# A change to a kernel

A Trainium2 kernel in raw Bass. Each change is traced through the code before it is run; then its result is given, and at the end why.

## The inputs

The reference program's inputs, by name, type and shape:

~~~text
L0_attn_hidden_states: float32 [4, 512, 512]
L0_attn_q_weight: float32 [512, 512]
L0_attn_q_scale: float32 [512]
L0_attn_k_weight: float32 [128, 512]
L0_attn_k_scale: float32 [128]
L0_attn_v_weight: float32 [128, 512]
L0_attn_v_scale: float32 [128]
L0_attn_o_weight: float32 [512, 512]
L0_attn_o_scale: float32 [512]
L0_ffn_w1: float32 [1792, 512]
L0_ffn_mean_w1: float32 [1792, 512]
L0_ffn_w2: float32 [512, 1792]
L0_ffn_mean_w2: float32 [512, 1792]
L0_ffn_w3: float32 [1792, 512]
L0_ffn_mean_w3: float32 [1792, 512]
~~~

## The kernel

This version passes the check below. Parts that the changes do not touch are left out, as marked.

~~~python
import numpy as np
import concourse.bass as bass
from concourse import mybir
from contextlib import ExitStack
FP32 = mybir.dt.float32
FP32R = mybir.dt.float32r
BF16 = mybir.dt.bfloat16
I32 = mybir.dt.int32
I8 = mybir.dt.int8
ALU = mybir.AluOpType
ACT = mybir.ActivationFunctionType
AX = mybir.AxisListType
P = 128
BATCH, SEQ, HID = 4, 512, 512
HEADS, KV_HEADS = 32, 8
HEAD_DIM = HID // HEADS
REP = HEADS // KV_HEADS
GROUPS = BATCH * KV_HEADS
INTER = 1792
KT = HID // P
# ... lines 21 to 27 stand in the diff
FLT_MAX = float(np.finfo(np.float32).max)
GUARD = 1e6
SHIFT_MAX = 3e38
ROWS = 3 * HEAD_DIM
# ... lines 32 to 34 left out
RING3 = (4, 5, 7)
ITEMS = (KTILE, QT, VTILE, QT + 1, QT + 2, QT + 3)
# ... lines 37 to 55 stand in the diff
def positive(eng, sem, value):
    if not isinstance(value, int) or value > 0:
        eng.wait_ge(sem, value)
# ... lines 59 to 65 stand in the diff
    def link(self, ins):
        ins.then_inc(self.sem, 1)
        self.k += 1
        self.eng.wait_ge(self.sem, self.base + self.k)
# ... lines 70 to 75 left out
def decoder_layer(nc, x, q_w, q_s, k_w, k_s, v_w, v_s, o_w, o_s, w1, m1, w2, m2, w3, m3, out):
# ... lines 77 to 79 left out
    def sems(name, n):
        return [sem(f"{name}{i}") for i in range(n)]
    def region(scope):
        return lambda name, shape, dt=FP32: scope.enter_context(nc.sbuf_tensor(name, shape, dt))
# ... lines 84 to 91 left out
    half = keep("minus_half", [P, NT])
    ones = keep("ones", [P, P])
    signs_o = keep("signs_o", [P, KT, HID], FP32R)
    fac_row = keep("fac_row", [P, 2, KT, P])
    sums = keep("sums", [P, P])
    dtot = keep("dtot", [P, 3])
# ... lines 98 to 105 stand in the diff
    q_slot = [mid(f"q_slot{s}", [P, 2, SEQ], FP32R) for s in range(4)]
    k_slot = [mid(f"k_slot{s}", [P, SEQ], FP32R) for s in range(4)]
    v_slot = [mid(f"v_slot{s}", [P, TT, 32]) for s in range(V_SLOTS)]
    nmx = [mid(f"nmx{s}", [P, REP * TT]) for s in range(2)]
    shift = [mid(f"shift{s}", [REP * TT, 2, P], FP32R) for s in range(2)]
    u_sb = [mid(f"u_sb{s}", [P, SEQ]) for s in range(2)]
    with ExitStack() as scope:
        sb = region(scope)
# ... lines 114 to 120 stand in the diff
        signs = sb("signs_qkv", [P, KT, BIT_IN], FP32R)
        scl = sb("scl", [P, WTILES])
        wstat = sb("wstat", [P, 6, WTILES])
# ... lines 124 to 155 left out
    with ExitStack() as scope:
        sb = region(scope)
        sb("below_sgn", [P, 2144])
        sgn = sb("sgn", [P, IT, 3, HID], I8)
    with ExitStack() as scope:
# ... lines 161 to 164 left out
        res = sb("res", [P, TT, HID])
    psum = ctx.enter_context(nc.psum_tensor("psum", [P, 8, 512], FP32))
# ... lines 167 to 173 stand in the diff
    wstat_ok = sem("wstat_ok")
    oscale_ok = sem("oscale_ok")
    sgn_ok = sem("sgn_ok")
    sgnT_ok = sem("sgnT_ok")
    signs_ok = sem("signs_ok")
# ... lines 179 to 187 left out
    xl_ok = sem("xl_ok")
# ... lines 189 to 194 left out
    yg_ok = sem("yg_ok")
    qh_ok = sem("qh_ok")
    ql_ok = sem("ql_ok")
    part_out = sems("part_out", Q_RING)
    vT_mm = sem("vT_mm")
    v_ok = sem("v_ok")
    slot_in = sems("slot_in", 4)
    slot_init = sem("slot_init")
    first_in = sem("first_in")
# ... lines 204 to 209 left out
    shift_in = sems("shift_in", 4)
    t_mm = sem("t_mm")
    exp_ok = sem("exp_ok")
# ... lines 213 to 219 stand in the diff
    sums_in = sem("sums_in")
    rec_out = sem("rec_out")
# ... lines 222 to 244 left out
    m_in = sems("m_in", RING)
# ... lines 246 to 257 left out
    hl_ok = sem("hl_ok")
    d_mm = sem("d_mm")
# ... lines 260 to 270 stand in the diff
    LAST_G = GROUPS - 1
# ... lines 272 to 282 stand in the diff
        return (6, 7, 6, 7)[n] if isinstance(b, int) else (6, 7, GATE, UP)[n]
    block = ctx.enter_context(nc.Block())
    SLOT_LOADS = 4 * 16
    STORES = 3 * 16
    def loaded(g):
        return SLOT_LOADS * (g // 4 + 1) + (FIRST_LOADS - SLOT_LOADS if g % 4 == 0 else 0)
    def stored(b, i):
        return STORES * ((5 * b + i) // Q_RING + 1)
    def first_heads(eng, part, jj, done):
        src = (q_hi, q_hi, q_lo)[part][1]
        for h in range(2):
# ... lines 294 to 304 stand in the diff
                          q_dram[g, 2 * h:2 * h + 2].rearrange("j r t -> r j t")).then_inc(done, 16)
            eng.dma_start(k_slot[s][HALF * h:HALF * h + ROWS].bitcast(FP32), k_dram[g]).then_inc(done, 16)
    def beside(g, kt):
        b, at = g // KV_HEADS + 1, 4 * (g % KV_HEADS) + kt
        if b == BATCH:
            return ("project", PROJECT_AT.index(at)) if at in PROJECT_AT else None
        at -= LATER[b]
        if XT_AT <= at < XT_AT + KT:
            return "xT", b, at - XT_AT
# ... lines 314 to 321 left out
        for kt in range(TT):
# ... lines 323 to 333 left out
    def ring_free(eng, user):
# ... lines 335 to 338 left out
        if kind == "max":
            eng.wait_ge(sh_lo, which[0] + 1)
        elif kind == "score":
            eng.wait_ge(exp_ok, score_number(*which) + 1)
        elif kind == "xT":
            eng.wait_ge(xe_ok, 4 * (which[0] - 1) + which[1] + 1)
        elif kind == "item" and which[2] == 0:
            eng.wait_ge(y0_ok, NI * (which[0] - 1) + which[1] + 1)
        elif kind == "item":
            eng.wait_ge(yq_ok, NI * which[0] + which[1] + 1)
        elif kind == "project":
            eng.wait_ge(oy_ok, which[0] + 1)
        else:
            eng.wait_ge(v_ok, which[0] + 1)
    @block.sync
    def _(sp):
        def load_tokens(b, t0, tiles):
            sp.dma_start(xn[:, t0:t0 + tiles, :], x[b].rearrange("(t p) c -> p t c", p=P)[:, t0:t0 + tiles, :]
                         ).then_inc(x_in[b], 16)
        def store_item(b, i):
# ... lines 359 to 365 stand in the diff
                return q_dram[g:g + 2, :, r:r + HEAD_DIM, :].rearrange("g j d t -> (g j) d t")
            sp.wait_ge(qh_ok, c + 1)
            sp.dma_start(place((0, HEAD_DIM)[i == 0]), hi).then_inc(part_out[c % Q_RING], 16)
            sp.dma_start(place((HEAD_DIM, 2 * HEAD_DIM)[i == 0]), hi).then_inc(part_out[c % Q_RING], 16)
            sp.wait_ge(ql_ok, c + 1)
            sp.dma_start(place((2 * HEAD_DIM, 0)[i == 0]), lo).then_inc(part_out[c % Q_RING], 16)
        def group_stored(g):
# ... lines 373 to 391 stand in the diff
        def load_shift(g, s):
            for part, ready in enumerate((sh_hi, sh_lo)):
                r = ROWS + part
                sp.wait_ge(ready, g + 1)
                sp.dma_start(q_slot[s][r:P:HALF].bitcast(FP32).rearrange("h j (t c) -> h (j t) c", c=P),
                             shift[s % 2][:, part, :].bitcast(FP32)).then_inc(shift_in[s], 16)
        def store_values(g, s):
            sp.wait_ge(u_ok, g + 1)
            sp.dma_start(u_dram.rearrange("b k r c t -> (b k r c) t")[bass.ds(P * g, P)], u_sb[s % 2][:]
                         ).then_inc(u_out[s % 2], 16)
# ... lines 402 to 412 stand in the diff
                sp.dma_start(sums[2 * REP * TT * k:2 * REP * TT * (k + 1)],
                             u_dram[bass.ds(b, 1), k, :, HEAD_DIM, :].rearrange("o r (q t) -> (o r) q t", q=TT)
                             ).then_inc(sums_in, 16)
        def load_residual(b, t0, tiles):
            sp.dma_start(x1[:, t0:t0 + tiles, :], x[bass.ds(b, 1)].rearrange("o (t p) c -> (o p) t c", p=P)[:, t0:t0 + tiles, :]
                         ).then_inc(x_again, 16)
        def load_weighted(b, kt):
            sp.dma_start(an[:, kt, :], u_dram[bass.ds(b, 1), kt].rearrange("o r c t -> (o r) c t")[:, 0:HEAD_DIM, :]
# ... lines 421 to 426 left out
        def store_reciprocals(b):
            sp.wait_ge(rec_ok, b + 1)
            settle(sp)
            sp.dma_start(rec_dram[bass.ds(b, 1)].rearrange("o h (q t) -> (o h q) t", q=TT), sums[:]).then_inc(rec_out, 16)
        def spread_reciprocals(b, kt):
            heads = rec_dram[bass.ds(b, 1), 2 * REP * kt:2 * REP * (kt + 1), :].rearrange("o h t -> (o h) t")
            sp.dma_start(al[:, kt, :].bitcast(FP32), heads.unsqueeze(1).to_broadcast([2 * REP, HEAD_DIM, SEQ])
                         ).then_inc(an_in, 16)
        def load_reciprocals(b):
            store_reciprocals(b)
            sp.wait_ge(rec_out, 16 * (b + 1))
# ... lines 438 to 451 stand in the diff
            if g < LAST_G:
                load_shift(g + 1, (s + 1) % 4)
            if g + 3 < GROUPS:
                positive(sp, t_mm, 16 * g)
                group_stored(g + 3)
                load_group(sp, g + 3, (s + 3) % 4, slot_in[(s + 3) % 4])
            if g > 0:
# ... lines 459 to 479 stand in the diff
                    sp.wait_ge(u_out[p], 16 * KV_HEADS // 2)
                load_sums(0)
            if b == BATCH - 2 and at == SLICES - 4:
                store_reciprocals(0)
                sp.wait_ge(v_ok, BATCH)
# ... lines 485 to 488 left out
            if b == BATCH - 1 and at == 0:
# ... lines 490 to 493 left out
            if b == BATCH - 1 and at == 4:
                for kt in range(1, KT):
                    spread_reciprocals(0, kt)
# ... lines 497 to 506 stand in the diff
        store_values(LAST_G, 3)
        def store_residual(b):
            sp.wait_ge(x1_ok, 4 * (b + 1))
            settle(sp)
            sp.dma_start(x1_dram[bass.ds(4 * b, 4)].rearrange("t p c -> p t c"), x1[:]).then_inc(x1_out, 16)
        for e in range(RING, IT):
            sp.wait_ge(wT_mm, 3 * (e - RING + 1))
            load_tile(e, stage[e % RING], (m1, m3, m2), m_in[e % RING])
        store_residual(0)
        for p in range(2):
            sp.wait_ge(u_out[p], 16 * GROUPS // 2)
        def finish_batch(b):
# ... lines 519 to 521 left out
            sp.dma_start(res[:], x1_dram[bass.ds(4 * b, TT)].rearrange("t p c -> p t c")).then_inc(res_in, 16)
# ... lines 523 to 547 left out
    def _(pool):
# ... lines 549 to 552 left out
        pool.wait_ge(const_ok, 2)
        nc.gpsimd.tensor_copy(ident16[:], ident[:]).then_inc(const_ok, 1)
# ... lines 555 to 561 stand in the diff
            pool.wait_ge(stat_ch, 9 * (b + 1))
            c = slice(TT * b, TT * (b + 1))
            nc.gpsimd.tensor_tensor(rstd[:, c], ve[:, c], half[:, c], ALU.pow).then_inc(rstd_ok, 1)
        token_factor(0)
        pool.wait_ge(rstd_ok, 1)
        for s in range(4):
            for h in range(2):
                nc.gpsimd.memset(k_slot[s][HALF * h + 32:HALF * h + HALF].bitcast(FP32), 1.0).then_inc(slot_init, 1)
        pool.wait_ge(slot_init, 8)
        for s in range(V_SLOTS):
            nc.gpsimd.memset(v_slot[s][:, :, HEAD_DIM:], 1.0).then_inc(slot_init, 1)
        def fill_values(g):
            nc.gpsimd.tensor_copy(v_slot[g % V_SLOTS][:, :, 0:HEAD_DIM], v_sb[:, g, :, :]).then_inc(vs_ok, 1)
        def norm_tokens(b, t):
            n = TT * b + t
            if t == 0:
                token_factor(b)
                pool.wait_ge(rstd_ok, b + 1)
            nc.gpsimd.tensor_scalar(xn[:, t, :], xn[:, t, :], mv[:, n, 0:1], rstd[:, n:n + 1],
                                    ALU.subtract, ALU.mult).then_inc(xn_ok, 1)
        pool.wait_ge(slot_init, 8 + V_SLOTS)
        def split_tokens(b, kt):
# ... lines 584 to 590 left out
            nc.gpsimd.tensor_tensor(lo, raw, hi.bitcast(FP32), ALU.subtract).then_inc(xl_ok, 1)
        def guard_item(b, i):
# ... lines 593 to 597 left out
            else:
                pool.wait_ge(ql_ok, 5 * b + (-1, 0, 1, 2, None, 3)[i])
            nc.gpsimd.tensor_scalar(alt, y, GUARD, -GUARD, ALU.min, ALU.max).then_inc(mask_ok, 1)
            nc.gpsimd.tensor_scalar(mask, y, wstat[:, 4, m:m + 1], 0.0, ALU.mult, ALU.is_equal).then_inc(mask_ok, 1)
        def split_item(b, i):
            c, n = 5 * b + STORED.index(i), NI * b + i
            pool.wait_ge(yg_ok, n + 1)
            if c >= Q_RING:
                pool.wait_ge(part_out[c % Q_RING], STORES * (c // Q_RING))
            if Q_RING <= c < Q_RING + 2:
                pool.wait_ge(slot_in[0], FIRST_LOADS)
                pool.wait_ge(first_in, FIRST_POOL)
            nc.gpsimd.tensor_copy(q_hi[c % Q_RING][:], g_alt[n % 2][:]).then_inc(qh_ok, 1)
# ... lines 611 to 638 stand in the diff
            nc.gpsimd.tensor_tensor(an[:, kt, :], an[:, kt, :], al[:, kt, :].bitcast(FP32), ALU.mult).then_inc(aT_ok, 1)
        def lo_attended_here(kt):
            pool.wait_ge(ah_ok, kt + 1)
            nc.gpsimd.tensor_tensor(al[:, kt, :], an[:, kt, :], ah[:, kt, :].bitcast(FP32), ALU.subtract).then_inc(al_ok, 1)
# ... lines 643 to 657 left out
        def pool_slice(g, kt):
            b, at = g // KV_HEADS, 4 * (g % KV_HEADS) + kt
            if 4 * g + kt == 3:
                split_item(0, 5)
            if kt == 3 and g + 2 < GROUPS:
                positive(pool, pv_mm, 4 * g)
                if (g + 2) % KV_HEADS == 0:
                    pool.wait_ge(v_ok, (g + 2) // KV_HEADS + 1)
# ... lines 666 to 668 left out
            if b + 1 < BATCH:
                now = at - LATER[b + 1]
# ... lines 671 to 692 left out
        def norm_factor(b):
            pool.wait_ge(ve2_ok, b + 1)
            nc.gpsimd.tensor_tensor(rstd2[:], ve2[:], half[:, 0:TT], ALU.pow).then_inc(rstd2_ok, 1)
# ... lines 696 to 713 left out
    def _(act):
        act.nop(nofuse=True).then_inc(silu_ok, CREDIT)
        def load_weight(src, t0, tiles, done):
            act.dma_start(w_nat[:, t0:t0 + tiles, :], src.rearrange("(t p) c -> p t c", p=P)).then_inc(done, 16)
        load_weight(k_w, KTILE, 1, w_in[0])
        load_weight(v_w, VTILE, 1, w_in[0])
        def magnitude(m):
            nc.scalar.activation(w_sgn[:, m, :], w_nat[:, m, :], ACT.Abs, accum_out=wstat[:, 0, m:m + 1]).then_inc(abs_ok, 1)
        def sign_tile(m):
            nc.scalar.activation(w_sgn[:, m, :], w_nat[:, m, :], ACT.Sign, scale=wstat[:, 2, m:m + 1]).then_inc(sgn_ok, 1)
        def signs_out(m):
            n = SIGN_ORDER.index(m)
            act.wait_ge(sgnT_ok, n + 1)
            dst = signs[:, :, m * P:(m + 1) * P] if m < OT else signs_o[:, :, (m - OT) * P:(m - OT + 1) * P]
            src = BANK[SIGN_BANK[n % 2]].bitcast(BF16)[:, 0:HID].rearrange("p (t c) -> p t c", c=P)
            nc.scalar.activation(dst, src, ACT.Copy).then_inc(signs_ok, 1)
        def scale_item(b, i, bank, half=None):
            n = NI * b + i
            c = slice(0, SEQ) if half is None else slice(HSEQ * half, HSEQ * (half + 1))
            if half == 0:
                act.wait_ge(q0_mm, NI * (b - 1) + i + 1)
            else:
                act.wait_ge(q_mm, n + 1)
            positive(act, yg_ok, n + 1 - Y_RING)
            nc.scalar.activation(yq[n % 2][:, c], BANK[bank][:, c], ACT.Copy, scale=wstat[:, 3, ITEMS[i]:ITEMS[i] + 1]
                                 ).then_inc(y0_ok if half == 0 else yq_ok, 1)
        def hi_item(i):
            act.wait_ge(yg_ok, i + 1)
            nc.scalar.activation(q_hi[STORED.index(i)][:], g_alt[i % 2][:], ACT.Copy).then_inc(qh_ok, 1)
        def values_out(b, bank):
            act.wait_ge(vT_mm, b + 1)
            nc.scalar.activation(v_sb[:, KV_HEADS * b:KV_HEADS * (b + 1), :, :],
                                 BANK[bank].rearrange("p (t h d) -> p h t d", t=TT, d=HEAD_DIM), ACT.Copy).then_inc(v_ok, 1)
# ... lines 747 to 790 stand in the diff
            nc.scalar.activation(fac_row[:, a, :, :].rearrange("p t c -> p (t c)"), BANK[FAC_BANK[a]], ACT.Copy).then_inc(fac_ok, 1)
        scale_item(0, 5, 5)
        def beside_out(user):
            kind, b, *which = user
            bank = ring_bank(user)
            if kind == "xT":
                kt = which[0]
                act.wait_ge(xT_ok, 4 * b + kt + 1)
                nc.scalar.activation(xn[:, :, kt * P:(kt + 1) * P], BANK[bank].rearrange("p (t c) -> p t c", c=P),
# ... lines 800 to 812 left out
        def act_slice(g, kt):
            for j in J_ORDER:
# ... lines 815 to 819 left out
                nc.scalar.activation(probs[kt][:, j, :], BANK[ring_bank(("score", g, kt, j))], ACT.Exp,
                                     scale=HEAD_DIM ** -0.5).then_inc(exp_ok, 1)
            if kt == 0 and g > 0:
                copy_u(g - 1)
            k = 4 * g + kt - SLICES * (BATCH - 1) - ATTENDED_AT - 1
            if 0 <= k < KT:
                hi_attended(0, k)
            for e in range(IT):
# ... lines 828 to 836 stand in the diff
            if g >= 2:
                act.wait_ge(u_out[g % 2], 16 * (g // 2))
            nc.scalar.activation(u_sb[g % 2][:], BANK[6], ACT.Copy).then_inc(u_ok, 1)
        for g in range(GROUPS):
# ... lines 841 to 843 left out
        def weights_out(e):
            for k, dst in enumerate((w1T, w3T, w2T)):
                act.wait_ge(wT_mm, 3 * e + k + 1)
                nc.scalar.activation(dst[:, e, :], BANK[3 * (e % 2) + k], ACT.Copy).then_inc(wT_ok, 1)
        for p in range(2):
            act.wait_ge(u_out[p], 16 * GROUPS // 2)
# ... lines 850 to 888 left out
    def _(dve):
# ... lines 890 to 894 left out
        def token_stats(b, t):
            if b == 0:
                dve.wait_ge(x0_in[t], 16)
            elif t == 0:
                dve.wait_ge(x_in[b], 32)
            v.bn_stats(stats[:, TT * b + t, :], xn[:, t, :]).then_inc(stat_ch, 1)
        def token_means(b):
# ... lines 902 to 905 left out
            c = slice(TT * b, TT * (b + 1))
            v.tensor_scalar(ve[:, c], mv[:, c, 1], EPS, None, ALU.add).then_inc(stat_ch, 1)
# ... lines 908 to 914 stand in the diff
            chain.link(v.tensor_tensor(wstat[:, 5, c], wstat[:, 1, c], scl[:, c], ALU.mult))
            chain.link(v.tensor_scalar(wstat[:, 0, c], wstat[:, 5, c], 0.0, 0.0, ALU.mult, ALU.is_equal))
            v.tensor_scalar(wstat[:, 4, c], wstat[:, 0, c], -1.0, 1.0, ALU.mult, ALU.add)
            v.tensor_scalar(wstat[:, 3, c], wstat[:, 5, c], -FLT_MAX, FLT_MAX, ALU.max, ALU.min).then_inc(oscale_ok, 1)
        for t in range(TT):
            token_stats(0, t)
        token_means(0)
        weight_scales(0)
# ... lines 923 to 931 stand in the diff
            if n < 3:
                dve.wait_ge(mask0_ok, 2 * n + 2)
# ... lines 934 to 937 left out
        def guard(i):
            y, alt, mask, m = yq[i % 2][:], g_alt[i % 2][:], g_mask[i % 2][:], ITEMS[i]
            dve.wait_ge(yq_ok, i + 1)
            if i >= 2:
                dve.wait_ge(ql_ok, 1)
            v.tensor_scalar(alt, y, GUARD, -GUARD, ALU.min, ALU.max).then_inc(mask0_ok, 1)
            v.tensor_scalar(mask, y, wstat[:, 4, m:m + 1], 0.0, ALU.mult, ALU.is_equal).then_inc(mask0_ok, 1)
            select_item(0, i)
        def lo_item(i):
            c = STORED.index(i)
            dve.wait_ge(qh_ok, c + 1)
            v.tensor_tensor(q_lo[c % Q_RING][:], g_alt[i % 2][:], q_hi[c % Q_RING][:].bitcast(FP32), ALU.subtract).then_inc(ql_ok, 1)
        for kt in range(KT):
# ... lines 951 to 963 stand in the diff
            pair = psum[:, 2 * jj:2 * jj + 2, :]
            column = nmx[g % 2][:].rearrange("p (h j t) -> p h j t", h=2, j=2)[:, :, jj, q]
            v.tensor_reduce(column, pair, AX.X, ALU.max, negate=True).then_inc(s_max, 1)
        def split_shift(g):
# ... lines 968 to 970 left out
            src = BANK[ring_bank(("max", g))][0:REP * TT, 0:P]
            v.tensor_scalar(shift[g % 2][:, 0, :], src, -SHIFT_MAX, SHIFT_MAX, ALU.max, ALU.min).then_inc(sh_hi, 1)
            dve.wait_ge(sh_hi, g + 1)
            v.scalar_tensor_tensor(shift[g % 2][:, 1, :], src, -SHIFT_MAX, shift[g % 2][:, 0, :].bitcast(FP32),
                                   ALU.max, ALU.subtract).then_inc(sh_lo, 1)
# ... lines 976 to 982 left out
        def lo_attended(b, kt):
            dve.wait_ge(ah_ok, 4 * b + kt + 1)
            v.tensor_tensor(al[:, kt, :], an[:, kt, :], ah[:, kt, :].bitcast(FP32), ALU.subtract).then_inc(al_ok, 1)
# ... lines 986 to 990 left out
        def scale_output(b, t, bank):
            dve.wait_ge(o_mm, 4 * b + t + 1)
            v.tensor_tensor(oy[:], BANK[bank], row[0], ALU.mult).then_inc(oy_ok, 1)
# ... lines 994 to 1016 left out
        def output_stats(t):
            dve.wait_ge(x1_ok, t + 1)
            c_chain.link(v.bn_stats(st2[:, t, :], x1[:, t, :]))
# ... lines 1020 to 1023 left out
        def second_norm(b, chain):
            settle(dve)
            for t in range(TT):
                last = v.bn_aggr(mv2[:, t, :], st2[:, t, :])
# ... lines 1028 to 1031 left out
            for t in range(TT):
                v.tensor_scalar(an[:, t, :], x1[:, t, :], mv2[:, t, 0:1], rstd2[:, t:t + 1],
                                ALU.subtract, ALU.mult).then_inc(xn2_ok, 1)
        per_batch = TT * 5 + 1
        c_chain = Chain(dve, c_ch)
        def weight_totals():
            dve.wait_ge(facc_ok, 3 * IT)
            v.tensor_reduce(dtot[:], dsum[:], AX.X, ALU.add).then_inc(dtot_ok, 1)
        def weight_means():
            dve.wait_ge(ctot_mm, 1)
            v.tensor_scalar(coeff[:], BANK[MEAN_BANK][:, 0:3], 1.0 / (INTER * HID), None, ALU.mult).then_inc(coeff_ok, 1)
        def dve_slice(g, kt):
            b, at = g // KV_HEADS, 4 * (g % KV_HEADS) + kt
            n = 8 * g + 2 * kt + S_AHEAD
            if b == BATCH - 1 and at - 1 in PROJECT_AT:
                t = PROJECT_AT.index(at - 1)
                if t == 0:
                    dve.wait_ge(fac_ok, 2)
                scale_output(0, t, ring_bank(("project", t)))
            for a in range(2):
# ... lines 1052 to 1061 stand in the diff
                        if at - LATER[b + 1] == ITEM_AT[i] + PRED_LAG:
                            select_item(b + 1, i)
# ... lines 1064 to 1067 left out
            if b == BATCH - 2 and at == INVERT_AT:
                invert_sums(0)
            if b == BATCH - 1:
                if at - 2 in PROJECT_AT:
                    select_output(PROJECT_AT.index(at - 2))
                if at - 4 in PROJECT_AT:
                    output_stats(PROJECT_AT.index(at - 4))
            if 4 * g + kt == TOTALS_SLICE:
                weight_totals()
            if 4 * g + kt == COEFF_SLICE:
# ... lines 1078 to 1094 stand in the diff
        for e in range(IT):
            slot = e % RING
            dve.wait_ge(m_in[slot], 48 * (e // RING + 1))
            for k in range(3):
                v.scalar_tensor_tensor(stage[slot][:, k, :], sgn[:, e, k, :], coeff[:, k:k + 1], stage[slot][:, k, :],
# ... lines 1100 to 1104 left out
        def lo_gate_up(done, src, parity):
            for k, w in enumerate((w1T, w3T)):
                dve.wait_ge(wh_ok, done + k + 1)
                v.tensor_tensor(wl[parity][:, k, :], w[:, bass.ds(src, 1), :].rearrange("p o c -> p (o c)"),
                                wh[parity][:, k, :].bitcast(FP32), ALU.subtract).then_inc(wl_ok, 1)
        def dve_tile(b, e, src, nxt, p):
# ... lines 1111 to 1115 left out
            v.tensor_tensor(hl[p][:], gate[:], hh[p][:].bitcast(FP32), ALU.subtract).then_inc(hl_ok, 1)
            dve.wait_ge(dh_ok, n + 1)
            v.tensor_tensor(dl[p][:], w2T[:, bass.ds(src, 1), :].rearrange("p o c -> p (o c)"),
                            dh[p][:].bitcast(FP32), ALU.subtract).then_inc(dl_ok, 1)
# ... lines 1120 to 1153 left out
    def _(pe):
# ... lines 1155 to 1157 left out
        def transpose_signs(m):
            n = SIGN_ORDER.index(m)
            pe.wait_ge(sgn_ok, n + 1)
            positive(pe, signs_ok, n - 1)
            for kt in range(KT):
                last = tr(BANK[SIGN_BANK[n % 2]].bitcast(BF16)[:, kt * P:(kt + 1) * P], w_sgn[:, m, kt * P:(kt + 1) * P], ident16[:])
            last.then_inc(sgnT_ok, 1)
        def transpose_tokens(b, kt, bank):
# ... lines 1166 to 1176 stand in the diff
        def transpose_values_in(b, bank):
            n = NI * b + VALUES
            pe.wait_ge(yg_ok, n + 1)
            for t in range(TT):
                last = tr(BANK[bank][:, t * P:(t + 1) * P], g_alt[n % 2][:, t * P:(t + 1) * P], ident[:])
            last.then_inc(vT_mm, 1)
        def first_item(i):
            positive(pe, yq_ok, i - 1)
# ... lines 1185 to 1191 stand in the diff
            for kt in range(KT):
# ... lines 1193 to 1215 stand in the diff
                    last = tr(BANK[FAC_BANK[a]][:, t * P:(t + 1) * P], wstat[:, 3 + a, OT + t:OT + t + 1].to_broadcast([P, P]), ident[:])
                last.then_inc(fac_mm, 1)
        def beside_in(user):
# ... lines 1219 to 1227 left out
            elif kind == "item":
                if which[0] == 0:
                    pe.wait_ge(xl_ok, KT * (b + 1))
# ... lines 1231 to 1233 left out
        def scores(nn):
            g, q, jj = nn // 8, nn % 8 // 2, nn % 2
            s = g % 4
            if nn % 8 == 0:
                pe.wait_ge(slot_in[s], loaded(g))
                if g == 0:
                    pe.wait_ge(first_in, FIRST_POOL)
            positive(pe, s_max, nn - 1)
            for h in (1, 0):
                rows = slice(HALF * h, HALF * h + ROWS)
                last = mm(BANK[2 * jj + h], q_slot[s][rows, jj, q * P:(q + 1) * P], k_slot[s][rows, :], start=True, stop=True)
            last.then_inc(s_mm, 1)
# ... lines 1246 to 1249 left out
        def shifted_scores(g, kt, j):
# ... lines 1251 to 1254 left out
            h, jj = divmod(j, 2)
# ... lines 1256 to 1258 left out
        def weigh_values(g, kt):
# ... lines 1260 to 1263 left out
            for j in range(REP):
                last = mm(psum[32 * j:32 * j + 32, 6, :], v_slot[g % V_SLOTS][:, kt, :], probs[kt][:, j, :],
                          start=(kt == 0), stop=(kt == TT - 1))
            last.then_inc(pv_mm, 1)
        def project(b, t, bank):
# ... lines 1269 to 1273 left out
            for kt in range(KT):
                mm(BANK[bank], ah[:, kt, t * P:(t + 1) * P], signs_o[:, kt, :], start=(kt == 0), stop=False)
                last = mm(BANK[bank], al[:, kt, t * P:(t + 1) * P], signs_o[:, kt, :],
                          start=False, stop=(kt == KT - 1))
            last.then_inc(o_mm, 1)
        def transpose_norm(b, kt):
# ... lines 1280 to 1287 left out
            for t in range(TT):
                last = tr(BANK[norm_bank(b, kt)][:, t * P:(t + 1) * P], an[:, t, kt * P:(kt + 1) * P], ident[:])
            last.then_inc(x2T_mm, 1)
        def pe_slice(g, kt):
# ... lines 1292 to 1304 left out
            elif g > 0:
# ... lines 1306 to 1308 left out
            if 4 * g + kt == MEANS_SLICE:
                pe.wait_ge(dtot_ok, 1)
                pe.wait_ge(s_max, S_USES)
# ... lines 1312 to 1330 stand in the diff
        for g in range(GROUPS):
            for kt in range(TT):
                pe_slice(g, kt)
        weigh_values(LAST_G, TT - 1)
        pe.wait_ge(u_ok, GROUPS)
        for e in range(IT):
            for k in range(3):
# ... lines 1338 to 1342 left out
                for t in range(TT):
                    last = tr(BANK[3 * (e % 2) + k][:, t * P:(t + 1) * P], stage[e % RING][:, k, t * P:(t + 1) * P], ident[:])
                last.then_inc(wT_mm, 1)
# ... lines 1346 to 1354 left out
        def gate_up(n, p, start=None):
            for k, (bank, used, done) in enumerate(((GATE, silu_ok, g_mm), (UP, h_ok, u_mm))):
                pe.wait_ge(wl_ok, 2 * n + k + 1)
                pe.wait_ge(used, CREDIT + n)
                for kt in range(KT):
                    c = slice(kt * P, (kt + 1) * P)
                    last = three(BANK[bank], wh[p][:, k, c], wl[p][:, k, c], fxh[:, kt, :], fxl[:, kt, :],
                                 kt == 0, kt == KT - 1)
                last.then_inc(done, 1)
        def down(n, p, first, final):
            pe.wait_ge(dl_ok, n + 1)
            pe.wait_ge(hl_ok, CREDIT + n + 1)
            for t in range(TT):
                c = slice(t * P, (t + 1) * P)
                last = three(BANK[DOWN + t], hh[p][:, c], hl[p][:, c], dh[p][:], dl[p][:], first, final)
            last.then_inc(d_mm, 1)
# ... lines 1371 to 1399 left out
def kernel(**inputs):
# ... lines 1401 to 1406 left out
    for name in _INS:
        a = _np.ascontiguousarray(inputs[name])
        arrays[f"in_{name}_dram"] = a
        args.append(nc.dram_tensor(f"in_{name}_dram", a.shape, _mybir.dt.from_np(a.dtype), kind="ExternalInput").ap())
    for i, (shape, dtype) in enumerate(_OUTS):
        dt = _mybir.dt.from_np(_np.dtype(dtype))
        args.append(nc.dram_tensor(f"out_{i}_dram", shape, dt, kind="ExternalOutput").ap())
# ... lines 1414 to 1416 left out
~~~

## The check

Each version is built for the chip and then run in the instruction-level simulator with its race detector on. The run must end, and the outputs must be finite and agree with the reference within bounds. A version can fail by a data race, a semaphore race, a deadlock, NaN or inf, wrong values, a read of memory that it has not written, or a refusal by the build. The simulator fills memory that was never written with NaN and refuses most reads of bytes that still belong to an earlier tile.

## Change 1, to the kernel above

~~~diff
--- before.py
+++ after.py
@@ -21,7 +21,7 @@
 TT = SEQ // P
 NT = BATCH * TT
 IT = INTER // P
-QT, KTILE, VTILE, OT = 0, 4, 5, 6
+KTILE, VTILE, QT, OT = 0, 1, 2, 6
 WTILES = 10
 BIT_IN = 768
 EPS = 1e-5
@@ -37,19 +37,19 @@
 VALUES = ITEMS.index(VTILE)
 STORED = tuple(i for i in range(len(ITEMS)) if i != VALUES)
 SLICES = KV_HEADS * TT
-LATER = (None, 3, 0, 0)
-XT_AT, SPLIT_AT, STATS_AT, AGGR_AT = 0, 1, 14, 18
-NORM_AT = (24, 26, 28, 30)
+LATER = (None, 2, 0, 0)
+XT_AT, SPLIT_AT, STATS_AT, AGGR_AT = 0, 1, 18, 22
+NORM_AT = (24, 25, 27, 28)
 ITEM_AT = tuple(5 + 3 * i for i in range(len(ITEMS)))
 GUARD_LAG, PRED_LAG = 2, 4
 VT_AT = 16
 STORE_AT = (8, 12, 16, 20, 24)
 TOKENS_AT = (4, 8)
-SELECT_AT = (2, 7)
-INVERT_AT, ATTENDED_AT = 27, 9
-PROJECT_AT = (22, 24, 26, 28)
+SELECT_AT = (6, 11)
+INVERT_AT, ATTENDED_AT = 27, 12
+PROJECT_AT = (20, 22, 24, 26)
 HSEQ = SEQ // 2
-DIFF_AT = tuple(range(5, 112, 8))
+DIFF_AT = tuple(range(8, 113, 8))
 SIGN_LAG = 2
 Q_RING = 3
 V_SLOTS = 3
@@ -59,7 +59,7 @@
 def settle(eng):
     eng.nop(nofuse=True)
 Y_RING = 2
-RING = 4
+RING, RING_HERE = 5, 4
 class Chain:
     def __init__(self, eng, sem):
         self.eng, self.sem, self.base, self.k, self.saved = eng, sem, 0, 0, 0
@@ -98,8 +98,7 @@
     coeff = keep("coeff", [P, 3])
     until_c = ExitStack()
     mid = region(until_c)
-    stage = [mid(f"stage{p}", [P, 3, HID]) for p in range(RING)]
-    wn, mn = stage[0::2], stage[1::2]
+    stage = [mid(f"stage{p}", [P, 3, HID]) for p in range(RING_HERE)]
     v_sb = mid("v_sb", [P, GROUPS, TT, HEAD_DIM])
     dsum = mid("dsum", [P, 3, IT])
     yq = [mid(f"yq{s}", [P, SEQ]) for s in range(Y_RING)]
@@ -114,7 +113,8 @@
         w_nat = sb("w_nat", [P, WTILES, HID])
         w_sgn = sb("w_sgn", [P, WTILES, HID], BF16)
     probs = [mid(f"probs{s}", [P, REP, SEQ]) for s in range(TT)]
-    mid("below_late", [P, 1280])
+    stage.append(mid("stage4", [P, 3, HID]))
+    wn, mn = stage[0::2], stage[1::2]
     with ExitStack() as scope:
         sb = region(scope)
         xn = sb("xn", [P, TT, HID])
@@ -167,7 +167,7 @@
     BANK = [psum[:, i, :] for i in range(8)]
     x0_in = sems("x0_in", TT)
     x_in = sems("x_in", BATCH)
-    w_in = sems("w_in", 3)
+    w_in = sems("w_in", 4)
     scl_in = sem("scl_in")
     const_ok = sem("const_ok")
     abs_ok = sem("abs_ok")
@@ -213,7 +213,7 @@
     pv_mm = sem("pv_mm")
     u_ok = sem("u_ok")
     u_out = sems("u_out", 2)
-    fw_in = sems("fw_in", 2)
+    fw_in = sems("fw_in", 3)
     fd_ok = sem("fd_ok")
     fsgn_ok = sem("fsgn_ok")
     facc_ok = sem("facc_ok")
@@ -260,11 +260,11 @@
     res_in = sem("res_in")
     res_ok = sem("res_ok")
     out_done = sem("out_done")
-    WEIGHT_SETS = ((KTILE, 2), (QT, 4), (OT, 4))
+    WEIGHT_SETS = ((KTILE, 3), (QT + 1, 3), (OT, 4))
     SIGN_ORDER = (KTILE, VTILE, QT, QT + 1, QT + 2, QT + 3, OT, OT + 1, OT + 2, OT + 3)
     SIGN_BANK = (6, 7)
     FAC_BANK = (6, 7)
-    FIRST_LOADS, FIRST_POOL = 8 * 16, 10 * 16
+    FIRST_LOADS, FIRST_POOL = 12 * 16, 6 * 16
     VT_BANK = 6
     WARM = 40
     NI = len(ITEMS)
@@ -272,11 +272,10 @@
     GATE, UP, DOWN = 0, 1, 2
     NORM_STEP = KT + TT
     LAG = 4
-    MT = KTILE + 2
     CREDIT = 4
     S_AHEAD = 14
     S_USES = GROUPS * 8
-    TOTALS_SLICE, MEANS_SLICE, COEFF_SLICE = 119, 120, 121
+    TOTALS_SLICE, MEANS_SLICE, COEFF_SLICE = 121, 122, 123
     NORM_TILES = (1, 2)
     MEAN_BANK = 0
     def norm_bank(b, n):
@@ -294,11 +293,11 @@
             r = HALF * h + HEAD_DIM * part
             eng.dma_start(q_slot[0][r:r + HEAD_DIM, jj, :].bitcast(FP32),
                           src[HEAD_DIM * (2 * h + jj):HEAD_DIM * (2 * h + jj + 1)].bitcast(FP32)).then_inc(done, 16)
-    def first_keys(eng, part):
+    def first_keys(eng, part, done):
         src = (q_lo, q_hi, q_hi)[part][0]
         for h in range(2):
             r = HALF * h + HEAD_DIM * part
-            eng.dma_start(k_slot[0][r:r + HEAD_DIM, :].bitcast(FP32), src[0:HEAD_DIM].bitcast(FP32)).then_inc(first_in, 16)
+            eng.dma_start(k_slot[0][r:r + HEAD_DIM, :].bitcast(FP32), src[0:HEAD_DIM].bitcast(FP32)).then_inc(done, 16)
     def load_group(eng, g, s, done):
         for h in range(2):
             eng.dma_start(q_slot[s][HALF * h:HALF * h + ROWS].bitcast(FP32),
@@ -359,7 +358,7 @@
             c = 5 * b + i
             m = ITEMS[STORED[i]]
             hi, lo = q_hi[c % Q_RING][:].bitcast(FP32), q_lo[c % Q_RING][:].bitcast(FP32)
-            g = KV_HEADS * b + 2 * m
+            g = KV_HEADS * b + 2 * (m - QT)
             def place(r):
                 if i == 0:
                     return k_dram[KV_HEADS * b:KV_HEADS * (b + 1), r:r + HEAD_DIM, :]
@@ -373,19 +372,40 @@
             b, m = g // KV_HEADS, g % KV_HEADS // 2
             for i in (0, 1 + m):
                 sp.wait_ge(part_out[(5 * b + i) % Q_RING], stored(b, i))
+        def load_tile(e, dst, sources, done):
+            for k in range(2):
+                sp.dma_start(dst[:, k, :], sources[k][bass.ds(e * P, P), :]).then_inc(done, 16)
+            sp.dma_start(dst[:, 2, :].rearrange("p (t c) -> p t c", c=P),
+                         sources[2][:, bass.ds(e * P, P)].rearrange("(t p) c -> p t c", p=P)).then_inc(done, 16)
+        def load_difference(e, part):
+            if part == 0:
+                if e >= 3:
+                    sp.wait_ge(facc_ok, 3 * (e - 2))
+                    sp.wait_ge(fsgn_ok, 3 * (e - 2))
+                load_tile(e, wn[e % 3], (w1, w3, w2), fw_in[e % 3])
+            else:
+                if e >= 2:
+                    sp.wait_ge(fd_ok, 3 * (e - 1))
+                load_tile(e, mn[e % 2], (m1, m3, m2), fw_in[e % 3])
         for t in range(TT):
             sp.dma_start(xn[:, t, :], x[0, t * P:(t + 1) * P, :]).then_inc(x0_in[t], 16)
-        sp.dma_start(w_nat[:, QT:QT + 4, :], q_w.rearrange("(t p) c -> p t c", p=P)).then_inc(w_in[1], 16)
+        sp.dma_start(w_nat[:, QT, :], q_w[0:P, :]).then_inc(w_in[1], 16)
+        sp.dma_start(w_nat[:, QT + 1:QT + 4, :], q_w.rearrange("(t p) c -> p t c", p=P)[:, 1:, :]).then_inc(w_in[2], 16)
         sp.wait_ge(xT_ok, KT)
         for t0 in range(0, TT, 2):
             load_tokens(1, t0, 2)
-        sp.dma_start(w_nat[:, OT:, :], o_w.rearrange("(t p) c -> p t c", p=P)).then_inc(w_in[2], 16)
+        sp.dma_start(w_nat[:, OT:, :], o_w.rearrange("(t p) c -> p t c", p=P)).then_inc(w_in[3], 16)
         sp.wait_ge(slot_init, 8 + V_SLOTS)
+        sp.wait_ge(qh_ok, 1)
+        first_keys(sp, 1, slot_in[0])
+        first_keys(sp, 2, slot_in[0])
         sp.wait_ge(qh_ok, 2)
         for part in range(2):
             first_heads(sp, part, 0, slot_in[0])
         store_item(0, 0)
         store_item(0, 1)
+        load_difference(0, 0)
+        load_difference(0, 1)
         group_stored(1)
         load_group(sp, 1, 1, slot_in[1])
         store_item(0, 2)
@@ -402,11 +422,6 @@
         load_shift(0, 0)
         group_stored(2)
         load_group(sp, 2, 2, slot_in[2])
-        def load_tile(e, dst, sources, done):
-            for k in range(2):
-                sp.dma_start(dst[:, k, :], sources[k][bass.ds(e * P, P), :]).then_inc(done, 16)
-            sp.dma_start(dst[:, 2, :].rearrange("p (t c) -> p t c", c=P),
-                         sources[2][:, bass.ds(e * P, P)].rearrange("(t p) c -> p t c", p=P)).then_inc(done, 16)
         def load_sums(b):
             settle(sp)
             for k in range(KT):
@@ -438,14 +453,6 @@
             settle(sp)
             for kt in range(KT):
                 spread_reciprocals(b, kt)
-        def load_difference(e, part):
-            if part == 0:
-                if e >= 2:
-                    sp.wait_ge(facc_ok, 3 * (e - 1))
-                    sp.wait_ge(fsgn_ok, 3 * (e - 1))
-                load_tile(e, wn[e % 2], (w1, w3, w2), fw_in[e % 2])
-            else:
-                load_tile(e, mn[e % 2], (m1, m3, m2), fw_in[e % 2])
         def sp_group(g):
             b, at = divmod(4 * g, SLICES)
             s = g % 4
@@ -459,21 +466,19 @@
                 store_values(g - 1, s + 3)
             if g < 2:
                 store_item(0, 3 + g)
+            later = 4 if b == 0 else 0
             if b + 1 < BATCH:
                 for i in range(5):
-                    if at == STORE_AT[i] + (LATER[b + 1] + 3) // 4 * 4:
+                    if at == STORE_AT[i] + later:
                         store_item(b + 1, i)
-            if b + 2 < BATCH and at == TOKENS_AT[0] + (LATER[b + 1] + 3) // 4 * 4:
+            if b + 2 < BATCH and at == TOKENS_AT[0] + later:
                 sp.wait_ge(xl_ok, KT * (b + 2))
                 load_tokens(b + 2, 0, 2)
-            if b + 2 < BATCH and at == TOKENS_AT[1] + (LATER[b + 1] + 3) // 4 * 4:
+            if b + 2 < BATCH and at == TOKENS_AT[1] + later:
                 load_tokens(b + 2, 2, 2)
-            if g == 0:
-                load_difference(0, 0)
-                load_difference(0, 1)
-            elif g % 2 == 1 and g // 2 + 1 < IT:
+            if g % 2 == 1 and g // 2 + 1 < IT:
                 load_difference(g // 2 + 1, 0)
-            elif g % 2 == 0 and g // 2 < IT:
+            elif 0 < g // 2 < IT and g % 2 == 0:
                 load_difference(g // 2, 1)
             if b == BATCH - 2 and at == SLICES - 12:
                 for p in range(2):
@@ -497,10 +502,14 @@
             if b == BATCH - 1 and at == 8:
                 for t0 in range(0, TT, 2):
                     load_residual(0, t0, 2)
-            if g >= GROUPS - 4:
-                e = g - GROUPS + 4
-                sp.wait_ge(facc_ok, 3 * (IT - 1 + e // 2))
-                sp.wait_ge(fsgn_ok, 3 * (IT - 1 + e // 2))
+            if g >= GROUPS - RING:
+                e = (4, 1, 0, 3, 2)[g - GROUPS + RING]
+                last = (IT - 3, IT - 2, IT - 2, IT - 1, IT - 1)[g - GROUPS + RING]
+                if e in (1, 3):
+                    sp.wait_ge(fd_ok, 3 * (last + 1))
+                else:
+                    sp.wait_ge(facc_ok, 3 * (last + 1))
+                    sp.wait_ge(fsgn_ok, 3 * (last + 1))
                 load_tile(e, stage[e], (m1, m3, m2), m_in[e])
         for g in range(GROUPS):
             sp_group(g)
@@ -555,7 +564,7 @@
         nc.gpsimd.memset(half[:], -0.5).then_inc(const_ok, 1)
         nc.gpsimd.memset(ones[:], 1.0).then_inc(const_ok, 1)
         pool.wait_ge(const_ok, 5)
-        for src, t0, tiles in ((q_s, QT, 4), (k_s, KTILE, 1), (v_s, VTILE, 1), (o_s, OT, 4)):
+        for src, t0, tiles in ((k_s, KTILE, 1), (q_s, QT, 4), (v_s, VTILE, 1), (o_s, OT, 4)):
             nc.gpsimd.dma_start(scl[:, t0:t0 + tiles], src.rearrange("(t p) -> p t", p=P),
                                 allow_slow_non_contiguous=True).then_inc(scl_in, 16)
         def token_factor(b):
@@ -611,28 +620,28 @@
             pool.wait_ge(qh_ok, c + 1)
             nc.gpsimd.tensor_tensor(q_lo[c % Q_RING][:], g_alt[n % 2][:], q_hi[c % Q_RING][:].bitcast(FP32), ALU.subtract
                                     ).then_inc(ql_ok, 1)
-        pool.wait_ge(qh_ok, 1)
-        first_keys(nc.gpsimd, 1)
-        first_keys(nc.gpsimd, 2)
         pool.wait_ge(ql_ok, 1)
-        first_keys(nc.gpsimd, 0)
+        first_keys(nc.gpsimd, 0, first_in)
         pool.wait_ge(qh_ok, 2)
-        for part in range(2):
-            first_heads(nc.gpsimd, part, 1, first_in)
+        first_heads(nc.gpsimd, 1, 1, first_in)
+        pool.wait_ge(ql_ok, 2)
+        first_heads(nc.gpsimd, 2, 1, first_in)
+        for t in range(2):
+            norm_tokens(1, t)
         guard_item(0, 3)
+        norm_tokens(1, 2)
+        split_item(0, 3)
         pool.wait_ge(v_ok, 1)
         fill_values(0)
         fill_values(1)
-        split_item(0, 3)
+        norm_tokens(1, 3)
         guard_item(0, 4)
         split_item(0, 4)
-        for t in range(TT):
-            norm_tokens(1, t)
         guard_item(0, 5)
         def difference(e, k):
             if k == 0:
-                pool.wait_ge(fw_in[e % 2], 96 * (e // 2 + 1))
-            nc.gpsimd.tensor_tensor(wn[e % 2][:, k, :], wn[e % 2][:, k, :], mn[e % 2][:, k, :], ALU.subtract).then_inc(fd_ok, 1)
+                pool.wait_ge(fw_in[e % 3], 96 * (e // 3 + 1))
+            nc.gpsimd.tensor_tensor(wn[e % 3][:, k, :], wn[e % 3][:, k, :], mn[e % 2][:, k, :], ALU.subtract).then_inc(fd_ok, 1)
         def attended_here(kt):
             if kt == 0:
                 pool.wait_ge(an_in, 128)
@@ -747,44 +756,45 @@
         act.wait_ge(w_in[0], 32)
         for m in (KTILE, VTILE):
             magnitude(m)
+        act.wait_ge(w_in[1], 16)
+        magnitude(QT)
         act.wait_ge(wstat_ok, 1)
-        for m in (KTILE, VTILE):
+        for m in (KTILE, VTILE, QT):
             sign_tile(m)
-        act.wait_ge(w_in[1], 16)
-        for m in range(QT, QT + 4):
-            magnitude(m)
-        for m in (KTILE, VTILE):
+        for m in (KTILE, VTILE, QT):
             signs_out(m)
-        act.wait_ge(wstat_ok, 2)
-        sign_tile(QT)
         for kt in range(KT):
             act.wait_ge(xT_ok, kt + 1)
             nc.scalar.activation(xh[:, kt, :], BANK[kt], ACT.Copy).then_inc(xh_ok, 1)
-        signs_out(QT)
         act.wait_ge(oscale_ok, 1)
         scale_item(0, 0, 4)
-        sign_tile(QT + 1)
+        act.wait_ge(w_in[2], 16)
+        magnitude(QT + 1)
+        magnitude(QT + 2)
         scale_item(0, 1, 5)
         hi_item(0)
-        sign_tile(QT + 2)
+        magnitude(QT + 3)
         hi_item(1)
+        first_heads(act, 0, 1, slot_in[0])
         act.wait_ge(ql_ok, 2)
-        for jj in range(2):
-            first_heads(act, 2, jj, slot_in[0])
-        signs_out(QT + 1)
+        first_heads(act, 2, 0, slot_in[0])
         scale_item(0, 2, 4)
-        signs_out(QT + 2)
-        sign_tile(QT + 3)
-        signs_out(QT + 3)
+        act.wait_ge(wstat_ok, 2)
+        for m in (QT + 1, QT + 2, QT + 3):
+            sign_tile(m)
+        for m in (QT + 1, QT + 2, QT + 3):
+            signs_out(m)
+        act.wait_ge(w_in[3], 16)
+        for m in range(OT, WTILES):
+            magnitude(m)
+        act.wait_ge(oscale_ok, 2)
         scale_item(0, 3, 5)
         values_out(0, VT_BANK)
-        act.wait_ge(w_in[2], 16)
-        for m in range(OT, WTILES):
-            magnitude(m)
-        scale_item(0, 4, 4)
         act.wait_ge(wstat_ok, 3)
         for m in range(OT, WTILES):
             sign_tile(m)
+        scale_item(0, 4, 4)
+        for m in range(OT, WTILES):
             signs_out(m)
         for a in range(2):
             act.wait_ge(fac_mm, a + 1)
@@ -828,9 +838,9 @@
                 k = 4 * g + kt - DIFF_AT[e] - SIGN_LAG
                 if 0 <= k < 3:
                     act.wait_ge(fd_ok, 3 * e + k + 1)
-                    nc.scalar.activation(sgn[:, e, k, :], wn[e % 2][:, k, :], ACT.Sign).then_inc(fsgn_ok, 1)
+                    nc.scalar.activation(sgn[:, e, k, :], wn[e % 3][:, k, :], ACT.Sign).then_inc(fsgn_ok, 1)
                 if 3 <= k < 6:
-                    nc.scalar.activation(mn[e % 2][:, k - 3, :], wn[e % 2][:, k - 3, :], ACT.Abs,
+                    nc.scalar.activation(wn[e % 3][:, k - 3, :], wn[e % 3][:, k - 3, :], ACT.Abs,
                                          accum_out=dsum[:, k - 3, e:e + 1]).then_inc(facc_ok, 1)
         def copy_u(g):
             act.wait_ge(pv_mm, 4 * g + 4)
@@ -908,7 +918,7 @@
         def weight_scales(n):
             t0, tiles = WEIGHT_SETS[n]
             c = slice(t0, t0 + tiles)
-            dve.wait_ge(abs_ok, (2, 6, 10)[n])
+            dve.wait_ge(abs_ok, (3, 6, 10)[n])
             chain.link(v.tensor_scalar(wstat[:, 1, c], wstat[:, 0, c], 1.0 / HID, 1e-8, ALU.mult, ALU.max))
             v.reciprocal(wstat[:, 2, c], wstat[:, 1, c]).then_inc(wstat_ok, 1)
         def output_scales(c):
@@ -923,9 +933,8 @@
         dve.wait_ge(rstd_ok, 1)
         for t in range(TT):
             v.tensor_scalar(xn[:, t, :], xn[:, t, :], mv[:, t, 0:1], rstd[:, t:t + 1], ALU.subtract, ALU.mult).then_inc(xn_ok, 1)
-        weight_scales(1)
         dve.wait_ge(scl_in, 64)
-        output_scales(slice(0, OT))
+        output_scales(slice(KTILE, QT + 1))
         dve.wait_ge(oscale_ok, 1)
         def select_item(b, i):
             n = NI * b + i
@@ -951,13 +960,14 @@
             dve.wait_ge(xh_ok, kt + 1)
             v.tensor_tensor(xl[:, kt, :], BANK[kt], xh[:, kt, :].bitcast(FP32), ALU.subtract).then_inc(xl_ok, 1)
         guard(0)
+        guard(1)
         lo_item(0)
-        guard(1)
         lo_item(1)
+        weight_scales(1)
+        output_scales(slice(QT + 1, OT))
         for t in range(TT):
             token_stats(1, t)
         token_means(1)
-        guard(2)
         def maxima(nn):
             g, q, jj = nn // 8, nn % 8 // 2, nn % 2
             dve.wait_ge(s_mm, nn + 1)
@@ -1052,10 +1062,9 @@
                 if n + a < S_USES:
                     maxima(n + a)
                 if a == 0 and b + 2 < BATCH:
-                    now = at - LATER[b + 1]
-                    if STATS_AT <= now < STATS_AT + TT:
-                        token_stats(b + 2, now - STATS_AT)
-                    if now == AGGR_AT:
+                    if STATS_AT <= at < STATS_AT + TT:
+                        token_stats(b + 2, at - STATS_AT)
+                    if at == AGGR_AT:
                         token_means(b + 2)
                 if a == 0 and b + 1 < BATCH:
                     for i in range(NI):
@@ -1078,17 +1087,18 @@
                 weight_means()
         for nn in range(S_AHEAD):
             maxima(nn)
+            if nn == 1:
+                guard(2)
             if nn in SELECT_AT:
                 select_item(0, 3 + SELECT_AT.index(nn))
             if nn == 5:
                 weight_scales(2)
                 output_scales(slice(OT, WTILES))
-            if nn == 8:
+            if nn == 9:
                 split_shift(0)
         for g in range(GROUPS):
             for kt in range(TT):
                 dve_slice(g, kt)
-        output_stats(TT - 1)
         second_norm(0, c_chain)
         dve.wait_ge(coeff_ok, 1)
         dve.wait_ge(fsgn_ok, 3 * IT)
@@ -1166,11 +1176,13 @@
             for t in range(TT):
                 last = tr(BANK[bank][:, t * P:(t + 1) * P], xn[:, t, kt * P:(kt + 1) * P], ident[:])
             last.then_inc(xT_ok, 1)
-        def project_item(b, i, bank, half=None):
+        def project_item(b, i, bank, half=None, first=False):
             m = ITEMS[i]
             w = slice(m * P, (m + 1) * P)
             c = slice(0, SEQ) if half is None else slice(HSEQ * half, HSEQ * (half + 1))
             for kt in range(KT):
+                if first:
+                    pe.wait_ge(xl_ok, kt + 1)
                 mm(BANK[bank][:, c], signs[:, kt, w], xh[:, kt, c], start=(kt == 0), stop=False)
                 last = mm(BANK[bank][:, c], signs[:, kt, w], xl[:, kt, c], start=False, stop=(kt == KT - 1))
             last.then_inc(q0_mm if half == 0 else q_mm, 1)
@@ -1185,7 +1197,7 @@
             project_item(0, i, 4 + i % 2)
         for _ in range(WARM):
             tr(BANK[5][:, 0:P], ident[:], ident[:])
-        for m in (KTILE, VTILE):
+        for m in (KTILE, VTILE, QT):
             transpose_signs(m)
         for t in range(TT):
             pe.wait_ge(xn_ok, t + 1)
@@ -1193,23 +1205,14 @@
                 last = tr(BANK[kt][:, t * P:(t + 1) * P], xn[:, t, kt * P:(kt + 1) * P], ident[:])
                 if t == TT - 1:
                     last.then_inc(xT_ok, 1)
-        transpose_signs(QT)
-        pe.wait_ge(signs_ok, 1)
-        for kt in range(KT):
-            pe.wait_ge(xl_ok, kt + 1)
-        first_item(0)
         pe.wait_ge(signs_ok, 3)
+        project_item(0, 0, 4, first=True)
         first_item(1)
         first_item(2)
-        transpose_signs(QT + 1)
-        transpose_signs(QT + 2)
-        pe.wait_ge(signs_ok, 4)
-        first_item(3)
-        def output_signs():
-            pe.wait_ge(v_ok, 1)
-            for m in range(OT, WTILES):
-                transpose_signs(m)
-            pe.wait_ge(oscale_ok, 2)
+        for m in (QT + 1, QT + 2, QT + 3):
+            transpose_signs(m)
+        def output_factors():
+            pe.wait_ge(oscale_ok, 3)
             pe.wait_ge(signs_ok, WTILES)
             for a in range(2):
                 for t in range(KT):
@@ -1312,19 +1315,22 @@
                 mm(BANK[MEAN_BANK][:, 0:3], ones[:], dtot[:], start=True, stop=True).then_inc(ctot_mm, 1)
         for nn in range(S_AHEAD):
             scores(nn)
-            if nn == 1:
-                transpose_signs(QT + 3)
-                pe.wait_ge(signs_ok, 5)
+            if nn == 2:
+                pe.wait_ge(signs_ok, OT)
+                first_item(3)
+            if nn == 4:
                 transpose_values_in(0, VT_BANK)
-            if nn == 3:
-                pe.wait_ge(signs_ok, OT)
+            if nn == 6:
                 first_item(4)
-            if nn == 6:
-                output_signs()
-            if nn == 8:
+            if 7 <= nn < 11:
+                pe.wait_ge(v_ok, 1)
+                transpose_signs(OT + nn - 7)
+            if nn == 9:
                 pe.wait_ge(yq_ok, 5)
                 transpose_maxima(0)
-            if nn == 9:
+            if nn == 11:
+                output_factors()
+            if nn == 12:
                 first_item(5)
         pe.wait_ge(fac_ok, 2)
         pe.wait_ge(yq_ok, NI)
~~~

### Trace

1. Hunks in order.
- Constants: weight tiles are renumbered to KTILE 0, VTILE 1, QT 2. The slice schedule tuples move. RING becomes 5, with RING_HERE 4.
- Memory: `stage4` replaces `below_late`, so `wn` is stages 0, 2, 4 and `mn` is stages 1, 3.
- Semaphores: `w_in` has 4 and `fw_in` 3. FIRST_LOADS becomes 12*16 and FIRST_POOL 6*16. Weight sets become 3, 3, 4.
- SP: `first_keys` takes `done`. SP issues key parts 1 and 2. `load_difference` moves earlier, and the final ring loads are reordered.
- Pool: its first DMAs, its `norm_tokens` order and `difference` (`% 3`) change.
- ACT: prologue reordered, `first_heads(act, 0, 1, slot_in[0])` added, Abs writes `wn`.
- DVE: `abs_ok` thresholds, guard order, select slots; the trailing `output_stats` goes.
- PE: project waits, sign transposes and factors are spread over the `nn` loop.

2. Do the first-load counts match? On slot_in[0], SP `first_keys` parts 1 and 2 give 4 DMAs, SP `first_heads` parts 0 and 1 for jj 0 give 4, ACT part 0 jj 1 gives 2, and ACT part 2 jj 0 gives 2. That is 12*16 = 192 = FIRST_LOADS. On first_in, Pool key part 0, head part 1 jj 1 and head part 2 jj 1 give 6*16 = 96. `loaded(4)` is 128 + 128 = 256 = 192 + 64. All heads and keys are covered: jj 0 has parts 0, 1, 2, and jj 1 has 0 (ACT), 1, 2 (Pool).

3. Is `stage4` over live early data? `w_nat` is 10*512*4 = 20480 bytes and `w_sgn` 10240, 30720 together. `probs` is 4*8192 = 32768 bytes over that range, so `stage4` begins past both. It takes 6144 bytes where the pad took 5120. The growth is 1 KiB, and the total cannot be formed from the printed lines.

4. Difference ring. `load_difference(e, 0)` runs at g = 2e-1 and part 1 at g = 2e; e = 0 runs in the prologue.
- e = 0: wn[0] = stage 0, mn[0] = stage 1; 96 on fw_in[0]. Pool waits `96 * (e // 3 + 1)` = 96.
- e = 3: wn[0] again, after `facc_ok >= 3` and `fsgn_ok >= 3`, so e = 0 is finished. mn[1] waits `fd_ok >= 6`, so e = 1's three subtracts are done. fw_in[0] reaches 192, the value Pool expects.
- e = 13: wn[1] waits for 33, mn[1] for fd_ok 36. The subtracts of e = 11 end at slice 98, before g = 26.
- Abs in place: `wn[e % 3][:, k - 3, :]` is read by Sign three slices earlier, with ACT's `t_mm` waits between, and nothing else reads the magnitude.

5. Final ring loads. g = 27 takes e = 4 (stage 4 = wn[2]; last user 11, 11 % 3 = 2). g = 28 takes 1 (mn[0], last 12). g = 29 takes 0 (wn[0], last 12). g = 30 takes 3 (mn[1], last 13). g = 31 takes 2 (wn[1], last 13). Each wait is 3*(last+1), matching its user. The last Abs is at slice 112+7 = 119, before TOTALS_SLICE 121.

6. Does the ACT prologue wait in a circle? `magnitude` of K, V, QT gives abs_ok 3; `weight_scales(0)` waits 3 and increments `wstat_ok`. PE transposes K, V, QT (n = 2 needs signs_ok 1), and ACT drains them. `oscale_ok` 1 covers columns 0 to 2, exactly what items 0, 1, 2 use. abs_ok 6 for set 1 follows `magnitude(QT + 3)`. `lo_item(1)` needs hi_item(1), which ACT issues without needing set 1. No cycle.

7. Later prologue. `scale_item(0, 3, 5)` needs PE at nn = 2, whose `signs_ok >= 6` ACT has already issued. `scale_item(0, 4, 4)` comes before the output `signs_out`, and its matmul is at nn = 6, before `transpose_signs(OT)` at nn = 7. `wstat_ok` 3 comes from DVE at nn = 5. Three `output_scales` calls meet `pe.wait_ge(oscale_ok, 3)`. No cycle here.

8. Pool. `guard_item(0, 3)` uses wstat column QT+1. Its y follows `scale_item(0, 3)`, which waited `oscale_ok` 2. `split_item(0, 3)` waits for select at DVE nn = 6, which needs no later Pool work. `norm_tokens(1, t)` waits for stat_ch 18, given by DVE before its maxima loop.

9. Removed `output_stats(TT - 1)`: the old last project was at 28, so `at` would have been 32. Now 26 + 4 = 30 lies inside the loop, so t = 3 is done there.

10. The new ACT DMA. The sequence is `hi_item(1)`, then `first_heads(act, 0, 1, slot_in[0])`, then `act.wait_ge(ql_ok, 2)`.
- Writer: `nc.scalar.activation(q_hi[STORED.index(i)][:], g_alt[i % 2][:], ACT.Copy).then_inc(qh_ok, 1)`. STORED is (0, 1, 3, 4, 5), so i = 1 writes q_hi[1].
- Reader: `src = (q_hi, q_hi, q_lo)[part][1]`, with part 0 giving q_hi[1]. For jj = 1 its two DMAs read partition rows 16 to 31 (h = 0) and 48 to 63 (h = 1).

Does anything order them? The body of `first_heads` is printed whole: source, loop, row and `dma_start`, with no wait. ACT's last wait before the DMA is `act.wait_ge(yg_ok, i + 1)` inside `hi_item`, which precedes the write and says nothing of its completion.

11. Could sharing the ACT queue order it? The Trainium skill's page "PSUM — Partial Sum Buffer" says a sequencer waits only for earlier engine instructions to be dispatched, not completed; its "DMA: Bandwidth & Descriptors" page says DMA engines do not wait on semaphores, so any wait must sit on the issuing sequencer. The 512-column activation is in the ACT datapath while the sequencer goes on to the DMA. No later wait reaches back.

The other DMA readers of q_hi[1] are ordered: SP runs `sp.wait_ge(qh_ok, 2)` and Pool runs `pool.wait_ge(qh_ok, 2)`. Before the change, both ACT DMAs stood after `act.wait_ge(ql_ok, 2)`, which follows DVE's `dve.wait_ge(qh_ok, c + 1)` with c = 1, so q_hi[1] had landed. The new DMA stands above that wait. It is a read after write between an ACT write and a DMA, with no semaphore in between.

12. Other reuse of the bytes: q_hi[1] is next written by item c = 4, guarded by `slot_in[0] >= FIRST_LOADS`, so that side is covered. The bank chosen for `max` of group 0 lies in left-out lines; `pe.wait_ge(yq_ok, 5)` before it suggests bank 4, and nothing is rested on it.

13. Weighing. Counts, rings and prologue waits agree in the printed lines. The one fault is the unordered pair on q_hi[1], present on every schedule and met in the prologue, before any score is computed. If the data were stale it could also give NaN or wrong scores, but the race detector should report the access first. The forecast is a data race between `hi_item(1)` and `first_heads(act, 0, 1, slot_in[0])`.

Verdict before the run: it fails with a data race (chance of passing: 12 in 100).

### Result

The version failed with a data race.

~~~text
RaceCondition: Single-core race (core 0)
READ(q_hi1) without proper synchronization with prior op WRITE(q_hi1) which is Activation instruction #22, but this READ is only synchronized with Activation instructions through #19. The current op is SDMA packets on HWDGE queue of Activation (qActDynamicHW) engines 0,1,2,3,4,5,6,7,8,9,10,11,12,13,14,15 (#2 on engine 0).
Prior Instruction I-1587 : ACT Activation wait:S[yg_ok]>=2 out=[dt.float32r@q_hi1_set:[[512, 128], [1, 512]]] in=[dt.float32@g_alt1_set:[[512, 128], [1, 512]], 0, 1, 0] func=ActivationFunctionType.Copy  update:S[qh_ok]++1
Current Instruction I-1588 : ACT DMACopy out=[dt.float32@q_slot0_set+512:[[1024, 16], [1, 512]]] in=[dt.float32@q_hi1_set+8192:[[512, 16], [1, 512]]] queue=qActDynamicHW mode=Copy oob_is_err=True cce_op=AluOpType.bypass single_packet=False ant_dge_precooked=False  update:S[slot_in0]+=16
~~~

## Trying a fix

Steps 10 and 11 found this fault: instruction #22, I-1587, is `hi_item(1)` writing q_hi1, and I-1588 is `first_heads(act, 0, 1, slot_in[0])` reading it, ordered only through #19. The repair is ACT's own wait for `qh_ok` 2, which keeps the early DMA.

~~~diff
--- before.py
+++ after.py
@@ -776,4 +776,5 @@
         magnitude(QT + 3)
         hi_item(1)
+        act.wait_ge(qh_ok, 2)
         first_heads(act, 0, 1, slot_in[0])
         act.wait_ge(ql_ok, 2)
~~~

Both counted increments of `qh_ok` come from the two `hi_item` calls issued above the wait, so it must end and cannot close a cycle. The third increment comes from Pool after its own wait for 2. No count or space changes. What remains is a fault that the early stop hid: the left-out lines around the sixth stage users, or the later schedule. The printed counts agree, so a pass is more likely than not. Chance of passing: 77 in 100.

The patched version passed the check.

The pass confirms that ACT's wait for `qh_ok` 2 cures the race and leaves no further fault that the check finds; the patched version was not run on a chip. The early DMA stays. Given up is only ACT's running on past `hi_item(1)` before that copy completes. The forecast's "sixth stage users" is false: the patched version has five stage buffers, `stage[0]` to `stage[4]`.

## Why change 1 failed

The rule that decides the case is in the PSUM page of the Trainium skill: the sequencer waits for earlier engine instructions to be dispatched, not completed, and an engine-attached increment is the completion signal. In the passing kernel Pool made this transfer, `first_heads(nc.gpsimd, part, 1, first_in)`, behind `pool.wait_ge(qh_ok, 2)`. On a chip the DMA could fetch stale bytes of `q_hi[1]`; how often is not run.

The trace in hindsight. Step 10 decided it, with step 11 supplying the rule.

Step 11 is false in "both ACT DMAs stood after `act.wait_ge(ql_ok, 2)`": there were two `first_heads` calls, hence four DMAs, and they read `q_lo[1]`. The transfer of `q_hi[1]` for jj 1 stood on Pool behind `pool.wait_ge(qh_ok, 2)`.

Step 4's "end at slice 98" and parts of step 8 rest on left-out Pool and DVE lines; step 12's bank 4 is a guess that it says it does not use.

The pass of the patched version clears the remaining doubts of steps 2, 4 to 9 and 12 for the simulator only.

To carry over. To carry over, when a DMA is moved to the queue of the engine that computes its source, look between the two for an explicit drain of that engine, for a wait on the producer's completion semaphore, or for a wait that can pass only after that completion, as ACT's wait for `ql_ok` 2 does; here a `qh_ok` wait on Pool did not travel with the transfer to ACT.
